# A change to a kernel

A Trainium2 kernel in raw Bass. Each change is traced through the code before it is run; then its result is given, and at the end why.

## The inputs

From the reference program:

~~~python
kernel_name = 'mk_lm_tower_d1_tok_ids256_r4_71a524'
~~~

The reference program's inputs, by name, type and shape:

~~~text
x: int32 [32, 512]
mask_BS_i0_1: int32 [32, 512]
itok_BS_0_299: int32 [32, 512]
L0_tok_skill_w: float32 [21]
L0_tok_skill_b: float32 [21]
L0_tok_att_w: float32 [21]
L0_tok_att_b: float32 [21]
L0_tok_mast_w: float32 [22]
L0_tok_mast_b: float32 [22]
L0_tok_proj_w: float32 [64, 64]
L0_tok_proj_b: float32 [64]
L0_attn_E: float32 [64, 256]
L0_attn_Dx: float32 [256, 64]
L0_attn_Dy: float32 [256, 64]
L0_ffn_gamma: float32 [64]
L0_ffn_beta: float32 [64]
L0_ffn_Wr: float32 [64, 8]
L0_ffn_br: float32 [8]
L0_ffn_W1: float32 [8, 64, 128]
L0_ffn_b1: float32 [8, 128]
L0_ffn_W2: float32 [8, 128, 64]
L0_ffn_b2: float32 [8, 64]
~~~

## The kernel

This version passes the check below. Parts that the changes do not touch are left out, as marked.

~~~python
from contextlib import ExitStack
import numpy as np
import concourse.bass as bass
from concourse import mybir
F32 = mybir.dt.float32
F16 = mybir.dt.float16
BF16 = mybir.dt.bfloat16
I32 = mybir.dt.int32
U32 = mybir.dt.uint32
ALU = mybir.AluOpType
ACT = mybir.ActivationFunctionType
AX_X = mybir.AxisListType.X
P = 128
B, S = 32, 512
C = S // P
J = B * C
D = 64
NS = 256
NK = NS // P
E = 8
HID = 128
NP = E // 2
SKILLS = 75
D3 = 21
NF = 4
PIECES = 3
KF = NF * PIECES * PIECES
DECAY = 0.97
EPS = 1e-5
L1_EPS = 1e-12
RSQRT_SEED = float(0x5F3759DF)
OFF = [0, 512, 896, 1152]
WIDE = [S - P * sc for sc in range(C)]
CAUSAL = OFF[-1] + WIDE[-1]
GROUP = 8
NG = J // GROUP
EXP_MASK = 0x7F800000
N_RES = 23
N_MLP = 14
class Steps:
    def __init__(self, eng, sem, base=0):
        self.eng, self.sem, self.base, self.n = eng, sem, base, 0
    def done(self, instruction):
        instruction.then_inc(self.sem, 1)
        self.n += 1
    def last(self):
        self.eng.wait_ge(self.sem, self.base + self.n)
def wait(eng, sem, value):
    if not isinstance(value, int) or value > 0:
        eng.wait_ge(sem, value)
def program(nc, x, r, skill_w, skill_b, att_w, att_b, mast_w, mast_b, proj_w, proj_b, Ea, Dx, Dy, gamma, beta,
            Wr, br, W1, b1, W2, b2, ident, masks, decays, out):
    with ExitStack() as ctx:
        def sb(name, shape, dt=F32):
            return ctx.enter_context(nc.sbuf_tensor(name, shape, dt))
        def sem(name):
            return ctx.enter_context(nc.semaphore(name))
        def scratch(name, shape, dt):
            return nc.dram_tensor(name, shape, dt, kind="Internal").ap()
        bank = [ctx.enter_context(nc.psum_tensor(f"bank{n}", [P, 512], F32)) for n in range(8)]
# ... lines 61 to 83 left out
        table_r = sb("table_r", [NF, D + NS])
        table_k = sb("table_k", [P, D + NS], BF16)
        dx_sb, dxT = sb("dx_sb", [P, NK, D]), sb("dxT", [D, NS])
        dy_sb, dyT = sb("dy_sb", [P, NK, D]), sb("dyT", [P, NS])
        dy_two = sb("dy_two", [P, NK, 2, D])
        e_sb, eT, e_mean = sb("e_sb", [D, NS]), sb("eT", [P, NK, D]), sb("e_mean", [P, NK])
        gam2, bet = sb("gam2", [P, 1]), sb("bet", [D, 1])
        bet_wide = sb("bet_wide", [D, P])
# ... lines 92 to 117 left out
        def over(array, at, *shape):
            n = int(np.prod(shape))
            flat = array.bitcast(F32)[:, at:at + n]
            return flat.rearrange("p (a b) -> p a b", a=shape[0]) if len(shape) == 2 else flat
        row_u, row_w, row_nz, row_any, row_one, row_d, row_rstd, row_zero = (
            over(skill_rows[0:B, :], n * S, S) for n in range(8))
        parts_flat = feat_parts[:].rearrange("p j n -> p (j n)")
        same_flat = same[:].rearrange("p side n -> p (side n)")
        relu_b = over(parts_flat, 0, NK, S)
        factor = over(same_flat, 0, 2, S)
        xs = over(parts_flat, 2 * S, NK, S)
        pm = over(parts_flat, 9 * S, CAUSAL)
        ub, ub_t = over(same_flat, 2 * S, C, D), over(same_flat, 2 * S + C * D, C, D)
        aT, a_sq, ones_d = sb("aT", [P, 2 * P]), sb("a_sq", [P, 2 * P]), sb("ones_d", [P, 2, 2])
        ys = over(parts_flat, 4 * S, NK, S)
        power = sb("power", [P, C])
        zT_sb = sb("zT_sb", [P, 2 * P])
# ... lines 135 to 147 left out
        tm = over(skill_rows[:], (E + NP) * S, NP, S)
        half, acc = over(parts_flat, 6 * S, 2, S), over(parts_flat, 8 * S, S)
        o_sb = sb("o_sb", [P, C, D])
        ld_x, ld_c, ld_w, ld_w2 = sem("ld_x"), sem("ld_c"), sem("ld_w"), sem("ld_w2")
# ... lines 152 to 164 left out
        parts_in, pe_parts, weights_in = sem("parts_in"), sem("pe_parts"), sem("weights_in")
        dve_set, attn_w_in, dy_in = sem("dve_set"), sem("attn_w_in"), sem("dy_in")
        tok_in = sem("tok_in")
        same_raw, same_in, pe_counts = sem("same_raw"), sem("same_in"), sem("pe_counts")
# ... lines 169 to 173 left out
        factors_in, scales_in = sem("factors_in"), sem("scales_in")
        pe_pre, pe_s, pe_a, pe_y, pe_var, pe_z = (sem("pe_pre"), sem("pe_s"), sem("pe_a"), sem("pe_y"), sem("pe_var"),
                                                  sem("pe_z"))
        pe_xT, pe_lg, pe_hid, pe_zz, pe_wT2, pe_fold = (
# ... lines 178 to 180 left out
        ac_z, pe_zT, ac_zT = sem("ac_z"), sem("pe_zT"), sem("ac_zT")
        dv_x, dv_diag, dv_y, dv_h = sem("dv_x"), sem("dv_diag"), sem("dv_y"), sem("dv_h")
        dv_relu = sem("dv_relu")
        dv_gap, dv_w, dv_tm, dv_out, dv_lg = sem("dv_gap"), sem("dv_w"), sem("dv_tm"), sem("dv_out"), sem("dv_lg")
        dv_var_z = sem("dv_var_z")
        res_steps, mlp_steps = sem("res_steps"), sem("mlp_steps")
        pool_steps = sem("pool_steps")
        dv_passed = sem("dv_passed")
        po_in, po_ub, po_xt, po_xc = sem("po_in"), sem("po_ub"), sem("po_xt"), sem("po_xc")
        po_xl, po_half, po_acc = sem("po_xl"), sem("po_half"), sem("po_acc")
        po_z_scale, po_h_scale = sem("po_z_scale"), sem("po_h_scale")
        mA, mB, zB, az, hA, hB, zA, ly = bank
        n_bank, h_bank, z_bank = [mA, mB], [hA, hB], [zA, zB]
        ly_lg = ly[:, 0:C * PIECES * E]
        ly_w = ly[:, P:2 * P]
        ly_x = ly[:, 256:512].bitcast(F16)
        ly_y = ly[:, 256:512]
        az_zv = az[:, 0:C * D + C]
        feat_bank, h0_bank = [bank[0], bank[6]], [bank[1], bank[7]]
        counts = bank[0][:, :].rearrange("p (j k) -> p j k", k=4)
        def wide(ap, n):
            return ap.unsqueeze(2).to_broadcast([ap.shape[0], ap.shape[1], n])
        def of_half(rows, half):
            chunks = rows.rearrange("p (c n) -> p c n", c=C)
            return chunks[:, 0:C:C - 1] if half == 0 else chunks[:, 1:C - 1]
        def h_of(b):
            return h_all[:, bass.ds(b * C * D, C * D)].rearrange("p (c d) -> p c d", c=C)
        block = ctx.enter_context(nc.Block())
        @block.sync
        def _(sp):
            sp.dma_start(xi[:], x.rearrange("b (c p) -> (b c) p", p=P)).then_inc(ld_x, 16)
            sp.dma_start(ri[:], r.rearrange("b (c p) -> (b c) p", p=P)).then_inc(ld_x, 16)
            sp.dma_start(ident_f[:], ident).then_inc(ld_c, 16)
            sp.dma_start(mask_sb[:], masks).then_inc(ld_c, 16)
            sp.dma_start(dec[:], decays).then_inc(ld_c, 16)
            sp.dma_start(proj_sb[:], proj_w).then_inc(ld_w, 16)
            sp.dma_start(projb[:], proj_b.unsqueeze(0)).then_inc(ld_w, 16)
            sp.wait_ge(zeroed, 1)
            sp.dma_start(s4[0:D3, 0:1], skill_w.unsqueeze(1)).then_inc(ld_w, 16)
            sp.dma_start(s4[D3:2 * D3, 1:2], att_w.unsqueeze(1)).then_inc(ld_w, 16)
            sp.dma_start(s4[2 * D3:D, 2:3], mast_w.unsqueeze(1)).then_inc(ld_w, 16)
            sp.dma_start(s4[0:D3, 3:4], skill_b.unsqueeze(1)).then_inc(ld_w, 16)
            sp.dma_start(s4[D3:2 * D3, 3:4], att_b.unsqueeze(1)).then_inc(ld_w, 16)
# ... lines 224 to 237 left out
            for g in range(PIECES):
                for piece in range(PIECES):
                    row = NF * (PIECES * g + piece)
                    sp.dma_start(table_k[row:row + NF, :], table_d[:, g, :]).then_inc(ld_table, 16)
            sp.wait_ge(updT_in, 1)
            sp.dma_start(upd_d, upd_T[:]).then_inc(st_upd, 16)
# ... lines 244 to 251 left out
            def load_factor(b):
                wait(sp, dv_x, 2 * b)
                row = factor_d[bass.ds(b, 1)].rearrange("o two t -> o (two t)")
                sp.dma_start(factor.rearrange("p two t -> p (two t)"), row.to_broadcast([P, 2 * S]))\
                  .then_inc(ld_factor, 16)
            def store(b):
                sp.wait_ge(dv_out, b + 1)
                sp.dma_start(out[bass.ds(b, 1)].rearrange("o (c p) d -> p (o c) d", p=P), o_sb[:]).then_inc(st_out, 16)
            def spread(b, side):
                sp.wait_ge(ac_wT, b + 1)
                sp.dma_start(w_d[side].rearrange("e (c p) -> (e c) p", c=C), wT[:]).then_inc(st_w, 16)
                sp.wait_ge(st_w, 16 * (b + 1))
                for n in range(2):
                    rows = w_d[side:side + 1].rearrange("o (q two) t -> o two q t", two=2)[:, n]
                    sp.dma_start(wb[side][n * D:(n + 1) * D], rows.to_broadcast([D, NP, S])).then_inc(ld_wb, 16)
            def turn(i, att, rt, done, ahead, side):
                if ahead:
                    load_factor(i + 1)
                if rt:
                    spread(i - 2, side)
                if done:
                    store(i - 4)
# ... lines 274 to 289 left out
        def _(pool):
# ... lines 291 to 300 left out
            def centred_input(b):
                if isinstance(b, int) and b == 0:
                    pool.wait_ge(scales_in, 1)
                    pool.wait_ge(h0_in, NG)
                wait(pool, po_ub, b)
                pool.tensor_tensor(ub_t[:], h_of(b), wide(mean_h0[:, bass.ds(b * C, C)], D), ALU.subtract)\
                    .then_inc(po_in, 1)
            def weighted_input(b):
                wait(pool, pe_a, b)
                pool.wait_ge(po_in, b + 1)
                pool.tensor_tensor(ub[:], ub_t[:], wide(u_scale[:, bass.ds(b * C, C)], D), ALU.mult).then_inc(po_ub, 1)
            def z_scale(b):
                pool.wait_ge(dv_var_z, b + 1)
                pool.tensor_tensor(t_z[:, 3, :], t_z[:, 2, :], power[:], ALU.pow).then_inc(po_z_scale, 1)
            def centred(b):
                pool.wait_ge(dv_h, b + 1)
                wait(pool, po_xc, b)
                pool.tensor_tensor(h_scale[:], t_h[:, 2, :], power[:], ALU.pow).then_inc(po_h_scale, 1)
                pool.tensor_tensor(xc_t[:], h_of(b), wide(h_mean[:], D), ALU.subtract).then_inc(po_xt, 1)
                wait(pool, po_xl, b)
                pool.wait_ge(po_h_scale, b + 1)
                pool.wait_ge(po_xt, b + 1)
                pool.tensor_tensor(xc[:], xc_t[:], wide(h_scale[:], D), ALU.mult).then_inc(po_xc, 1)
            def centred_low(b):
                pool.wait_ge(ac_xh, b + 1)
                pool.tensor_tensor(x_p[:, :, D:2 * D], xc[:], x_p[:, :, 0:D], ALU.subtract).then_inc(po_xl, 1)
            def add_pairs(b, n):
                pool.wait_ge(dv_tm, NP * b + 2 * n + 2)
                wait(pool, po_acc, b)
                pool.tensor_tensor(half[:, n, :], tm[:, 2 * n, :], tm[:, 2 * n + 1, :], ALU.add).then_inc(po_half, 1)
            def add_halves(b):
                pool.wait_ge(po_half, 2 * b + 2)
                wait(pool, pe_fold, b)
                pool.tensor_tensor(acc[:], half[:, 0, :], half[:, 1, :], ALU.add).then_inc(po_acc, 1)
            def turn(i, att, res, rt, mlp, done, ahead, side):
                if res:
                    z_scale(i - 1)
                    centred(i - 1)
                if done:
                    add_pairs(i - 4, 1)
                    add_halves(i - 4)
                if ahead:
                    centred_input(i + 1)
                if res:
                    centred_low(i - 1)
                if ahead:
                    weighted_input(i + 1)
                if mlp:
                    add_pairs(i - 3, 0)
            centred_input(0)
# ... lines 351 to 366 left out
        def _(act):
# ... lines 368 to 378 left out
            def group(g, side):
                act.wait_ge(pe_h0, g + 1)
                act.activation(h_all[:, bass.ds(g * GROUP * D, GROUP * D)], h0_bank[side][:, :], ACT.Copy)\
                   .then_inc(h0_in, 1)
                for n in range(GROUP // 2 - 1):
                    act.wait_ge(pe_g2, (GROUP // 2) * g + n + 1)
                    for k in range(2):
                        pre = bank[2 + n][:, k * NS:(k + 1) * NS]
                        act.activation(pre, pre, ACT.Relu,
                                       accum_out=upd_sum[:, bass.ds(g * GROUP + 2 * n + k, 1)]).then_inc(sum_a, 1)
            with act.Fori(0, NG // 2) as pair:
                group(2 * pair, 0)
                group(2 * pair + 1, 1)
            def off_diagonal(b, sc):
                act.wait_ge(dv_diag, C * b + sc + 1)
                wait(act, pe_a, b)
                act.activation(pm[:, OFF[sc] + P:OFF[sc] + WIDE[sc]], n_bank[sc % 2][:, P:WIDE[sc]], ACT.Copy)\
                   .then_inc(ac_off, 1)
            def attn_T(b):
                act.wait_ge(pe_a, b + 1)
                wait(act, pe_y, NK * b)
                act.activation(aT[:], az[:, 0:2 * P], ACT.Copy).then_inc(ac_aT, 1)
            def attn_square(b):
                wait(act, pe_var, b)
                act.activation(a_sq[:], az[:, 0:2 * P], ACT.Square).then_inc(ac_sq, 1)
            def centred_high(b):
                act.wait_ge(po_xc, b + 1)
                wait(act, pe_xT, b)
                act.activation(x_p[:, :, 0:D], xc[:], ACT.Copy).then_inc(ac_xh, 1)
            def centred_T(b, side):
                act.wait_ge(pe_xT, b + 1)
                wait(act, pe_hid, E * (b - 1))
                act.activation(xT[side][:], ly_x, ACT.Copy).then_inc(ac_xT, 1)
            def gelu(b, e):
                if isinstance(b, int) and b + e == 0:
                    act.wait_ge(weights_in, 1)
                act.wait_ge(pe_hid, E * b + e + 1)
                wait(act, pe_zz, NP * (b - 1) + e // 2 + 1)
                act.activation(hid[:, e, :], h_bank[e % 2][:, :], ACT.Gelu, bias=b1T[:, e:e + 1],
                               scale=w1_scale[:, e:e + 1]).then_inc(ac_gelu, 1)
            def tanh(b):
                act.wait_ge(dv_gap, b + 1)
                act.activation(tanh_g[:], gap[:], ACT.Tanh, scale=0.5).then_inc(ac_tanh, 1)
            def weights_T(b):
                act.wait_ge(pe_wT2, b + 1)
                wait(act, st_w, 16 * b)
                wait(act, dv_tm, NP * (b - 1))
                act.activation(wT[:], ly_w[0:C * E, :], ACT.Copy).then_inc(ac_wT, 1)
            def z_T(b):
                act.wait_ge(pe_zT, b + 1)
                wait(act, pe_z, b)
                act.activation(zT_sb[:], az[:, 0:2 * P], ACT.Copy).then_inc(ac_zT, 1)
            def z_copy(b):
                act.wait_ge(pe_z, b + 1)
                wait(act, dv_h, b)
                act.activation(zv_sb[:], az_zv, ACT.Copy).then_inc(ac_z, 1)
            def turn(i, att, res, rt, mlp, done, ahead, side):
                r, t, k = i - 1, i - 2, i - 3
                if att:
                    off_diagonal(i, 0)
                if mlp:
                    gelu(k, 0)
                if att:
                    off_diagonal(i, 1)
                if mlp:
                    gelu(k, 1)
                if att:
                    off_diagonal(i, 2)
                if mlp:
                    gelu(k, 2)
                    gelu(k, 3)
                if rt:
                    tanh(t)
                if att:
                    attn_T(i)
                    attn_square(i)
                if mlp:
                    gelu(k, 4)
                if res:
                    centred_high(r)
                if rt:
                    weights_T(t)
                if mlp:
                    gelu(k, 5)
                    gelu(k, 6)
                    gelu(k, 7)
                if res:
                    centred_T(r, 1 - side)
                if att:
                    z_T(i)
                    z_copy(i)
# ... lines 470 to 482 left out
        def _(dve):
            s = Steps(dve, dve_set)
            def op(instruction):
                s.done(instruction)
                s.last()
            def rsqrt(y, v, t, chain):
                chain.done(dve.tensor_scalar(y.bitcast(I32), v.bitcast(I32), -0.5, RSQRT_SEED, ALU.mult, ALU.add))
                for _ in range(3):
                    chain.last()
                    chain.done(dve.tensor_tensor(t, y, y, ALU.mult))
                    chain.last()
                    chain.done(dve.scalar_tensor_tensor(t, t, -0.5, v, ALU.mult, ALU.mult))
                    chain.last()
                    chain.done(dve.scalar_tensor_tensor(y, t, 1.5, y, ALU.add, ALU.mult))
            def variance(st, var, t, chain):
                chain.done(dve.tensor_tensor(t, st[:, :, 1], st[:, :, 4], ALU.subtract))
                chain.done(dve.tensor_tensor(var, st[:, :, 2], st[:, :, 5], ALU.add))
                chain.last()
                chain.done(dve.scalar_tensor_tensor(t, t, 0.25, t, ALU.mult, ALU.mult))
                chain.last()
                chain.done(dve.scalar_tensor_tensor(var, var, 1.0 / D, t, ALU.mult, ALU.add))
            def mean(st, m, t, chain):
                chain.done(dve.tensor_tensor(t, st[:, :, 1], st[:, :, 4], ALU.add))
                chain.last()
                chain.done(dve.tensor_scalar(m, t, 0.5, None, ALU.mult))
# ... lines 508 to 510 left out
            dve.wait_ge(ints_f, 2)
            dve.tensor_scalar(skill_row[:], xf[:], float(SKILLS), -1.0, ALU.min, ALU.max).then_inc(rows_ready, 1)
            dve.wait_ge(ld_c, 48)
            dve.tensor_copy(ident_h[:], ident_f[:]).then_inc(ids_ready, 1)
# ... lines 515 to 519 left out
            dve.memset(ones_row[:, NF - 1:NF], 1.0).then_inc(ids_ready, 1)
            dve.memset(table_k[:], 0.0).then_inc(table_zeroed, 1)
            dve.wait_ge(pe_tok_T, 1)
            op(dve.tensor_copy(skill_T[:], bank[1][:, 0:P]))
# ... lines 524 to 546 left out
            def equal(b, side):
                wait(dve, pe_counts, b - 1)
                for sc in range(C):
                    dve.tensor_scalar(same[:, side, sc * (S + P):(sc + 1) * S],
                                      skill_rows[:, bass.ds(b * S + sc * P, WIDE[sc])],
                                      skill_T[:, bass.ds(b * C + sc, 1)], None, ALU.is_equal).then_inc(same_raw, 1)
                dve.wait_ge(same_raw, C * (b + 1))
                own = same[:, side, :].rearrange("p (c w) -> p c w", c=C)[:, :, 0:P]
                dve.tensor_tensor(own, own, upto_b[:].unsqueeze(1).to_broadcast([P, C, P]), ALU.mult)\
                   .then_inc(same_in, 1)
            for q in range(4):
                dve.wait_ge(ld_rows[q], 16)
                n = B // 8
                if q == 0:
                    equal(0, 0)
                    equal(1, 1)
                with dve.Fori(max(1, n * q), n * (q + 1)) as pair:
                    equal(2 * pair, 0)
                    equal(2 * pair + 1, 1)
# ... lines 566 to 570 left out
            op(dve.tensor_copy(attempts[:], counts[:, :, 0]))
            op(dve.tensor_scalar(feat_t[:], attempts[:], 1.0, None, ALU.max))
            op(dve.reciprocal(feat_t[:], feat_t[:]))
            op(dve.tensor_reduce(newton[:], counts[:, :, 1:4], AX_X, ALU.add))
# ... lines 575 to 590 left out
            def features(g, side):
                dve.wait_ge(pe_featT, g + 1)
                dve.tensor_copy(feat_k[:, bass.ds(g * GROUP * P, GROUP * P)], feat_bank[side][:, :].bitcast(BF16))\
                   .then_inc(featT_in, 1)
            def group(g, side):
# ... lines 596 to 600 left out
                for k in range(2):
                    at = g * GROUP + GROUP - 2 + k
                    pre = bank[5][:, k * NS:(k + 1) * NS]
                    dve.tensor_scalar(pre, pre, 0.0, None, ALU.max, ALU.add,
                                      accum_out=upd_sum[:, bass.ds(at, 1)]).then_inc(sum_v, 1)
                dve.wait_ge(h0_bn, GROUP * (g + 1))
# ... lines 607 to 633 left out
            def power_of_two(scale, inverse):
                op(dve.tensor_scalar(scale, scale, 1e-30, None, ALU.max))
                op(dve.tensor_scalar(scale.bitcast(I32), scale.bitcast(I32), EXP_MASK, None, ALU.bitwise_and))
                op(dve.reciprocal(inverse, scale))
# ... lines 638 to 649 left out
            op(dve.memset(ones_d[:], 0.0))
            for half, cols in ((0, (0, 1)), (1, (1, 0))):
                for n, col in enumerate(cols):
                    op(dve.memset(ones_d[half * D:(half + 1) * D, n, col:col + 1], 1.0 / D))
            dve.wait_ge(pe_bias, 1)
            op(dve.tensor_copy(b1T[:], bank[5][:, 16:24]))
# ... lines 656 to 662 left out
            op(dve.tensor_copy(dyT[:], bank[4][:, 0:NS]))
            dve.nop().then_inc(attn_w_in, 1)
            grow = DECAY / L1_EPS
            op(dve.memset(row_zero, 0.0))
# ... lines 667 to 670 left out
            op(dve.tensor_scalar(row_nz, row_u, 0.0, None, ALU.is_gt))
            op(dve.tensor_tensor_scan(row_any, row_nz, row_zero, 0.0, ALU.max, ALU.add))
            op(dve.tensor_copy(row_one[:, 3:S], row_any[:, 0:S - 3]))
            op(dve.tensor_tensor(row_w, row_w, row_one, ALU.max))
            op(dve.tensor_scalar(row_one, row_one, -grow, grow, ALU.mult, ALU.add))
            op(dve.tensor_tensor_scan(row_any, row_one, row_w, 0.0, ALU.mult, ALU.add))
            op(dve.tensor_scalar(row_d[:, 1:S], row_any[:, 0:S - 1], 1.0, DECAY, ALU.min, ALU.mult))
            op(dve.tensor_tensor(row_d, row_d, row_u, ALU.add))
            op(dve.tensor_scalar(row_d, row_d, L1_EPS, None, ALU.max))
            op(dve.reciprocal(row_w, row_d))
            op(dve.tensor_scalar(row_nz, row_w, DECAY, None, ALU.mult))
            dve.tensor_tensor(row_w, row_w, row_rstd, ALU.mult).then_inc(factors_in, 1)
            w1T_ps = bank[6][:, :].rearrange("h (e d) -> h e d", e=E)
            op(dve.tensor_reduce(w1_scale[:], w1T_ps, AX_X, ALU.max, apply_absolute_value=True))
            power_of_two(w1_scale[:], w1_inv[:])
            op(dve.tensor_tensor(w1T[:], w1T_ps, wide(w1_inv[:], D), ALU.mult))
            op(dve.tensor_copy(w1_p[:, 0, :, 0, :], w1T[:]))
            op(dve.tensor_copy(w1_p[:, 0, :, 1, :], w1T[:]))
            op(dve.tensor_tensor(w1_p[:, 1, :, 0, :], w1T[:], w1_p[:, 0, :, 0, :], ALU.subtract))
            dve.tensor_copy(w1_p[:, 1, :, 1, :], w1_p[:, 1, :, 0, :]).then_inc(parts_in, 1)
            def scan(b):
                dve.wait_ge(ld_factor, 16 * (b + 1))
                wait(dve, pe_s, C * b)
                wait(dve, dv_y, 2 * NK * b)
                for k in range(NK):
                    dve.wait_ge(pe_pre, NK * b + k + 1)
                    dve.scalar_tensor_tensor(relu_b[:, k, :], n_bank[k][:, :], 0.0, factor[:, 1, :], ALU.max, ALU.mult)\
                       .then_inc(dv_relu, 1)
                for k in range(NK):
                    dve.wait_ge(dv_relu, NK * b + k + 1)
                    dve.tensor_tensor_scan(xs[:, k, :], factor[:, 0, :], relu_b[:, k, :], 0.0, ALU.mult, ALU.add)\
                       .then_inc(dv_x, 1)
            def diagonal(b, sc):
                dve.wait_ge(pe_s, C * b + sc + 1)
                wait(dve, pe_a, b)
                dve.tensor_tensor(pm[:, OFF[sc]:OFF[sc] + P], n_bank[sc % 2][:, 0:P], causal_f, ALU.mult)\
                   .then_inc(dv_diag, 1)
            def finish(b):
                dve.wait_ge(pe_fold, b + 1)
                wait(dve, st_out, 16 * b)
                dve.tensor_tensor(o_sb[:], ly_y.rearrange("p (c d) -> p c d", c=C), h_of(b), ALU.add)\
                   .then_inc(dv_out, 1)
            def halves(st, t, w, s):
                s.done(dve.tensor_tensor(t, st[:, :, 1], st[:, :, 4], ALU.subtract))
                s.done(dve.tensor_tensor(w, st[:, :, 2], st[:, :, 5], ALU.add))
            def gate(b, half):
                dve.wait_ge(pe_y, 2 * b + half + 1)
                wait(dve, pe_zT, b)
                core = n_bank[half][:, :].rearrange("p (k c n) -> p k c n", k=NK, c=2)
                for k in range(NK):
                    dve.scalar_tensor_tensor(of_half(ys[:, k], half), core[:, k], 0.0, of_half(xs[:, k], half),
                                             ALU.max, ALU.mult).then_inc(dv_y, 1)
            def z_stats(b, s):
                dve.wait_ge(ac_z, b + 1)
                for c in range(C):
                    s.done(dve.bn_stats(st_z[:, c, :], z_sb[:, c, :]))
            def z_halves(b, s):
                s.last()
                halves(st_z, t_z[:, 0, :], t_z[:, 1, :], s)
                s.done(dve.tensor_tensor(eps_a[:], var_a, dec[:, C:2 * C], ALU.add))
            def z_parts(b, s):
                s.last()
                t, w = t_z[:, 0, :], t_z[:, 1, :]
                s.done(dve.scalar_tensor_tensor(t, t, 0.25, t, ALU.mult, ALU.mult))
                s.done(dve.scalar_tensor_tensor(w, w, 1.0 / (D * EPS), eps_a[:], ALU.mult, ALU.add))
            def z_var(b, s):
                s.last()
                dve.scalar_tensor_tensor(t_z[:, 2, :], t_z[:, 1, :], EPS, t_z[:, 0, :], ALU.mult, ALU.add).then_inc(dv_var_z, 1)
            def residual(b, s):
                dve.wait_ge(po_z_scale, b + 1)
                for c in range(C):
                    h = h_all[:, bass.ds(b * C * D + c * D, D)]
                    s.done(dve.scalar_tensor_tensor(h, z_sb[:, c, :], t_z[:, 3, c:c + 1], h, ALU.mult, ALU.add))
            def h_stats(b, s):
                s.last()
                dve.nop().then_inc(dv_passed, 1)
                for c in range(C):
                    s.done(dve.bn_stats(st_h[:, c, :], h_all[:, bass.ds(b * C * D + c * D, D)]))
            def h_halves(b, s):
                s.last()
                wait(dve, po_xc, b)
                halves(st_h, t_h[:, 0, :], t_h[:, 1, :], s)
                s.done(dve.tensor_tensor(t_h[:, 3, :], st_h[:, :, 1], st_h[:, :, 4], ALU.add))
            def h_parts(b, s):
                s.last()
                t, w = t_h[:, 0, :], t_h[:, 1, :]
                s.done(dve.scalar_tensor_tensor(t, t, 0.25, t, ALU.mult, ALU.mult))
                s.done(dve.tensor_scalar(w, w, (1.0 + EPS) / D, EPS * EPS, ALU.mult, ALU.add))
                s.done(dve.tensor_scalar(h_mean[:], t_h[:, 3, :], 0.5, None, ALU.mult))
            def h_var(b, s):
                s.last()
                dve.scalar_tensor_tensor(t_h[:, 2, :], t_h[:, 0, :], 1.0 + EPS, t_h[:, 1, :], ALU.mult, ALU.add)\
                   .then_inc(dv_h, 1)
            def logit_sum(b, s):
                dve.wait_ge(pe_lg, b + 1)
                dve.tensor_reduce(lg[:], ly_lg.rearrange("p (c k e) -> p c e k", c=C, k=PIECES), AX_X, ALU.add)\
                   .then_inc(dv_lg, 1)
            def logit_bias(b, s):
                dve.wait_ge(dv_lg, b + 1)
                s.done(dve.tensor_tensor(lg[:], lg[:], br_sb[:].unsqueeze(1).to_broadcast([P, C, E]), ALU.add))
            def largest(b, s):
                s.last()
                dve.nop().then_inc(dv_passed, 1)
                for c in range(C):
                    s.done(dve.max(top[:, c, :], lg[:, c, :]))
            def which(b, s):
                s.last()
                dve.tensor_tensor(gap[:], top[:, :, 0], top[:, :, 1], ALU.subtract).then_inc(dv_gap, 1)
                for c in range(C):
                    s.done(dve.max_index(top_i[:, c, :], top[:, c, :], lg[:, c, :]))
            def one_hot(b, s):
                s.last()
                iota = dec[:, 2 * C:2 * C + E].unsqueeze(1).to_broadcast([P, C, E])
                for k in range(2):
                    s.done(dve.tensor_tensor(pick[:, k], iota, wide(top_i[:, :, k], E), ALU.is_equal))
            def softmax(b, s):
                dve.wait_ge(ac_tanh, b + 1)
                s.done(dve.tensor_scalar(wgt[:, 0, :], tanh_g[:], 0.5, 0.5, ALU.mult, ALU.add))
                s.done(dve.tensor_scalar(wgt[:, 1, :], tanh_g[:], -0.5, 0.5, ALU.mult, ALU.add))
            def place(b, s):
                s.last()
                s.done(dve.tensor_tensor(pick[:].rearrange("p k c e -> p (k c) e"),
                                         pick[:].rearrange("p k c e -> p (k c) e"),
                                         wide(wgt[:].rearrange("p k c -> p (k c)"), E), ALU.mult))
            def merge(b, s):
                s.last()
                if isinstance(b, int) and b == 0:
                    dve.wait_ge(w_zeroed, 1)
                wait(dve, pe_wT2, b)
                dve.tensor_tensor(w_flat[:, 0:C * E].rearrange("p (e c) -> p c e", c=C), pick[:, 0], pick[:, 1],
                                  ALU.add).then_inc(dv_w, 1)
            def weigh(b, q, side):
                dve.wait_ge(pe_zz, NP * b + q + 1)
                dve.wait_ge(ld_wb, 32 * (b + 1))
                wait(dve, po_half, 2 * (b - 1) + q // 2 + 1)
                dve.scalar_tensor_tensor(tm[:, q, :], z_bank[q % 2][:, :], b2_pair[:, q:q + 1], wb[side][:, q, :],
                                         ALU.add, ALU.mult)\
                   .then_inc(dv_tm, 1)
            def turn(i, att, res, rt, mlp, done, ahead, side):
                r, t, k = i - 1, i - 2, i - 3
                n = Steps(dve, res_steps, N_RES * r)
                m = Steps(dve, mlp_steps, N_MLP * t)
                if res:
                    z_stats(r, n)
                    z_halves(r, n)
                    z_parts(r, n)
                if att:
                    diagonal(i, 0)
                if res:
                    z_var(r, n)
                if rt:
                    logit_sum(t, m)
                    logit_bias(t, m)
                if att:
                    diagonal(i, 1)
                if rt:
                    largest(t, m)
                if res:
                    residual(r, n)
                if att:
                    diagonal(i, 2)
                if res:
                    h_stats(r, n)
                if att:
                    diagonal(i, 3)
                if res:
                    h_halves(r, n)
                    h_parts(r, n)
                    h_var(r, n)
                if rt:
                    which(t, m)
                    one_hot(t, m)
                    softmax(t, m)
                    place(t, m)
                    merge(t, m)
                if mlp:
                    weigh(k, 0, 1 - side)
                    weigh(k, 1, 1 - side)
                if att:
                    gate(i, 0)
                    gate(i, 1)
                if done:
                    finish(i - 4)
                if ahead:
                    scan(i + 1)
                if mlp:
                    weigh(k, 2, 1 - side)
                    weigh(k, 3, 1 - side)
                assert n.n in (0, N_RES) and m.n in (0, N_MLP), (n.n, m.n)
            scan(0)
            op(dve.tensor_scalar(feat_t[:], var_h0[:], 1.0 + EPS, EPS * EPS, ALU.mult, ALU.add))
            rsqrt(u_scale[:], feat_t[:], newton[:], s)
            s.last()
            op(dve.tensor_tensor(u_scale[:].rearrange("p (b c) -> p b c", c=C),
                                 u_scale[:].rearrange("p (b c) -> p b c", c=C),
                                 dec[:, 0:C].unsqueeze(1).to_broadcast([P, B, C]), ALU.mult))
            dve.nop().then_inc(scales_in, 1)
            dve.wait_ge(pe_parts, 1)
            op(dve.tensor_copy(w1k[:, 0].rearrange("p e h -> p (e h)"), bank[2][:, :].bitcast(F16)))
            dve.tensor_copy(w1k[:, 1].rearrange("p e h -> p (e h)"), bank[3][:, :].bitcast(F16)).then_inc(weights_in, 1)
            turn(0, True, False, False, False, False, True, 0)
            turn(1, True, True, False, False, False, True, 1)
            turn(2, True, True, True, False, False, True, 0)
            turn(3, True, True, True, True, False, True, 1)
# ... lines 875 to 884 left out
        def _(pe):
# ... lines 886 to 890 left out
            pe.transpose(bank[2][0:D, 0:D], proj_sb[:], ident_f[0:D, 0:D])
            for k in range(NK):
                last = pe.transpose(bank[2][0:D, D + k * P:D + (k + 1) * P], dx_sb[:, k, :], ident_f[:])
            last.then_inc(pe_wT, 1)
# ... lines 895 to 902 left out
            def count(b, side):
                pe.wait_ge(same_in, b + 1)
                for tc in range(C):
                    for sc in range(tc + 1):
                        at = sc * S + P * tc
                        last = pe.matmul(bank[0][:, bass.ds((b * C + tc) * 4, 4)], same[:, side, at:at + P],
                                         right_parts[:, bass.ds(b * C + sc, 1), :].rearrange("p o k -> p (o k)"),
                                         start=(sc == 0), stop=(sc == tc))
                last.then_inc(pe_counts, 1)
            pe.wait_ge(tok_in, 1)
# ... lines 913 to 915 left out
            def features(g, side):
                wait(pe, featT_in, g - 1)
                for n in range(GROUP):
                    last = pe.transpose(feat_bank[side][:, :].bitcast(BF16)[:, n * P:(n + 1) * P],
                                        feat_parts[:, bass.ds(g * GROUP + n, 1), :].rearrange("p o k -> p (o k)"),
                                        ident_b[:])
                last.then_inc(pe_featT, 1)
            def group(g, side):
                pe.wait_ge(featT_in, g + 1)
                wait(pe, h0_bn, GROUP * (g - 1))
                for n in range(GROUP):
                    last = pe.matmul(h0_bank[side][:, n * D:(n + 1) * D], feat_k[:, bass.ds((g * GROUP + n) * P, P)],
                                     table_k[:, 0:D], start=True, stop=True)
                last.then_inc(pe_h0, 1)
                for n in range(GROUP // 2):
                    if n < GROUP // 2 - 1:
                        wait(pe, sum_a, (GROUP - 2) * g + (2 * n + 2 - (GROUP - 2)) if not isinstance(g, int) or g
                             else 0)
                    else:
                        wait(pe, sum_v, 2 * g)
                    for k in range(2):
                        last = pe.matmul(bank[2 + n][:, k * NS:(k + 1) * NS],
                                         feat_k[:, bass.ds((g * GROUP + 2 * n + k) * P, P)],
                                         table_k[:, D:D + NS], start=True, stop=True)
                    last.then_inc(pe_g2, 1)
            pe.wait_ge(feats_in, 1)
# ... lines 942 to 957 left out
            pe.transpose(bank[1][:, P:2 * P], rstd[:], ident_f[:]).then_inc(pe_updT, 1)
            pe.wait_ge(ld_w2, 16 * 6)
            pe.wait_ge(ld_w3, 16 * 6)
            pe.wait_ge(wide_beta, 1)
            for e in range(E):
                pe.matmul(bank[5][:, e:e + 1], w1_sb[:, e, :], bet[:], start=True, stop=True)
            pe.matmul(bank[5][:, E:2 * E], bet_wide[:], wr_sb[0:D, :], start=True, stop=True)
            pe.transpose(bank[5][:, 16:24], b1_sb[:], ident_f[0:E, 0:E])
            pe.transpose(bank[5][:, 24:24 + NP], b2_sb[:], ident_f[0:NP, 0:NP])
            for k in range(NK):
                pe.transpose(bank[5][:, P + k * D:P + (k + 1) * D], e_sb[:, k * P:(k + 1) * P], ident_f[0:D, 0:D])
            pe.wait_ge(dy_in, 1)
            for k in range(NK):
                pe.transpose(bank[4][:, k * P:(k + 1) * P], dy_two[:, k].rearrange("p two d -> p (two d)"), ident_f[:])
            pe.wait_ge(gammas_in, 1)
            for e in range(E):
                last = pe.transpose(bank[6][:, e * D:(e + 1) * D], w1g[:, e, :], ident_f[0:D, 0:D])
            last.then_inc(pe_bias, 1)
            def update(b):
                for k in range(NK):
                    wait(pe, dv_y, 2 * NK * b + NK * (k - 1))
                    pe.matmul(n_bank[k][:, :], table_k[:, D + k * P:D + (k + 1) * P],
                              feat_k[:, bass.ds(b * S, S)], start=True, stop=True).then_inc(pe_pre, 1)
            def scores(b, sc):
                if sc == 0:
                    pe.wait_ge(dv_x, NK * (b + 1))
                if sc >= 2:
                    pe.wait_ge(dv_diag, C * b + sc - 1)
                    pe.wait_ge(ac_off, (C - 1) * b + sc - 1)
                for k in range(NK):
                    last = pe.matmul(n_bank[sc % 2][:, 0:WIDE[sc]], xs[:, k, sc * P:(sc + 1) * P],
                                     xs[:, k, sc * P:S], start=(k == 0), stop=(k == NK - 1))
                last.then_inc(pe_s, 1)
            def values(b):
                pe.wait_ge(po_ub, b + 1)
                wait(pe, ac_z, b)
                pe.wait_ge(dv_diag, C * (b + 1))
                pe.wait_ge(ac_off, (C - 1) * (b + 1))
                def block(half, sc, cols, first, last):
                    return pe.matmul(az[half * D:(half + 1) * D, cols], ub[:, sc, :], weights(half, sc),
                                     start=first, stop=last)
                def weights(half, sc):
                    rows = pm[:, OFF[sc]:OFF[sc] + WIDE[sc]]
                    if half:
                        return rows[:, P:3 * P] if sc == 0 else rows[:, 0:(3 - sc) * P]
                    if sc == 0:
                        return rows.rearrange("p (c n) -> p c n", n=P)[:, 0:C:C - 1]
                    return rows[:, (3 - sc) * P:(4 - sc) * P]
                two, second = slice(0, 2 * P), slice(P, 2 * P)
                block(0, 0, two, True, False)
                block(1, 0, two, True, False)
                block(0, 1, second, False, False)
                block(1, 1, two, False, False)
                block(0, 2, second, False, False)
                block(1, 2, second, False, True)
                block(0, 3, second, False, True).then_inc(pe_a, 1)
            def y_core(b):
                pe.wait_ge(ac_aT, b + 1)
                if isinstance(b, int) and b == 0:
                    pe.wait_ge(attn_w_in, 1)
                for k in range(NK):
                    for half in range(2):
                        rows = slice(half * D, (half + 1) * D)
                        last = pe.matmul(n_bank[half][:, k * 2 * P:(k + 1) * 2 * P], dyT[rows, k * P:(k + 1) * P],
                                         aT[rows, :], start=True, stop=True)
                        if k == NK - 1:
                            last.then_inc(pe_y, 1)
            def attn_var(b):
                pe.wait_ge(ac_sq, b + 1)
                for n in range(2):
                    last = pe.matmul(az[:, C * D + 2 * n:C * D + 2 * n + 2], a_sq[:, n * P:(n + 1) * P], ones_d[:, n, :],
                                     start=True, stop=True)
                last.then_inc(pe_var, 1)
            def z_out(b):
                pe.wait_ge(dv_y, 2 * NK * (b + 1))
                for k in range(NK):
                    for n in range(2):
                        last = pe.matmul(az[n * D:(n + 1) * D, 0:2 * P], eT[:, k, :],
                                         ys[:, k, n * 2 * P:(n + 1) * 2 * P], start=(k == 0), stop=(k == NK - 1))
                last.then_inc(pe_zT, 1)
            def z_rows(b):
                pe.wait_ge(ac_zT, b + 1)
                for c in range(2):
                    z = az[:, 0:C * D].rearrange("p (n c d) -> p c n d", n=2, c=2)[:, c]
                    last = pe.transpose(z, zT_sb[:, c * P:(c + 1) * P], ident_f[:])
                last.then_inc(pe_z, 1)
            def centred_T(b):
                pe.wait_ge(po_xl, b + 1)
                wait(pe, dv_w, b)
                wait(pe, ac_wT, b)
                wait(pe, dv_out, b - 2)
                for c in range(C):
                    last = pe.transpose(ly_x[:, c * P:(c + 1) * P], x_p[:, c, :], ident_h[:])
                last.then_inc(pe_xT, 1)
            def logits(b, side):
                if isinstance(b, int) and b == 0:
                    pe.wait_ge(weights_in, 1)
                pe.wait_ge(ac_xT, b + 1)
                n = PIECES * E
                for c in range(C):
                    last = pe.matmul(ly[:, c * n:(c + 1) * n], xT[side][:, c * P:(c + 1) * P],
                                     wr_p[:].rearrange("p k e -> p (k e)"), start=True, stop=True)
                last.then_inc(pe_lg, 1)
            def hidden(b, e, side):
                pe.wait_ge(ac_xT, b + 1)
                wait(pe, ac_gelu, E * b + e - 1)
                pe.matmul(h_bank[e % 2][:, :], w1k[:, 0, e, :], xT[side][:], start=True, stop=False)
                pe.matmul(h_bank[e % 2][:, :], w1k[:, 1, e, :], xT[side][:], start=False, stop=True).then_inc(pe_hid, 1)
            def expert_out(b, q):
                pe.wait_ge(ac_gelu, E * b + 2 * q + 2)
                wait(pe, dv_tm, NP * b + q - 1)
                pe.matmul(z_bank[q % 2][0:D, :], w2_sb[:, 2 * q, :], hid[:, 2 * q, :], start=True, stop=True)
                pe.matmul(z_bank[q % 2][D:P, :], w2_sb[:, 2 * q + 1, :], hid[:, 2 * q + 1, :], start=True, stop=True)\
                  .then_inc(pe_zz, 1)
            def weights_T(b):
                pe.wait_ge(dv_w, b + 1)
                wait(pe, dv_out, b - 2)
                pe.transpose(ly_w, w_flat[:], ident_f[:]).then_inc(pe_wT2, 1)
            def fold(b):
                pe.wait_ge(po_acc, b + 1)
                if isinstance(b, int):
                    pe.wait_ge(ac_wT, min(b + 3, B))
                else:
                    pe.wait_ge(ac_wT, b + 3)
                for c in range(C):
                    last = pe.matmul(ly[:, 256 + c * D:256 + (c + 1) * D], acc[:, c * P:(c + 1) * P], fold_f[:],
                                     start=True, stop=True)
                last.then_inc(pe_fold, 1)
            def turn(i, att, res, rt, mlp, done, ahead, side):
                r, t, k = i - 1, i - 2, i - 3
                if att:
                    scores(i, 0)
                if mlp:
                    hidden(k, 0, 1 - side)
                if att:
                    scores(i, 1)
                if mlp:
                    hidden(k, 1, 1 - side)
                if att:
                    scores(i, 2)
                    scores(i, 3)
                if mlp:
                    hidden(k, 2, 1 - side)
                if mlp:
                    hidden(k, 3, 1 - side)
                    hidden(k, 4, 1 - side)
                if att:
                    values(i)
                if mlp:
                    expert_out(k, 0)
                    expert_out(k, 1)
                if rt:
                    weights_T(t)
                if att:
                    y_core(i)
                if mlp:
                    hidden(k, 5, 1 - side)
                if done:
                    fold(i - 4)
                if att:
                    attn_var(i)
                if mlp:
                    hidden(k, 6, 1 - side)
                if ahead:
                    update(i + 1)
                if mlp:
                    hidden(k, 7, 1 - side)
                if res:
                    centred_T(r)
                if att:
                    z_out(i)
                if mlp:
                    expert_out(k, 2)
                    expert_out(k, 3)
                if att:
                    z_rows(i)
                if res:
                    logits(r, 1 - side)
            pe.wait_ge(updT_in, 1)
            update(0)
            pe.wait_ge(parts_in, 1)
            for part in range(2):
                for e in range(E):
                    last = pe.transpose(bank[2 + part][:, :].bitcast(F16)[:, e * P:(e + 1) * P],
# ... lines 1142 to 1156 left out
_INS = ["x", "mask_BS_i0_1", "L0_tok_skill_w", "L0_tok_skill_b", "L0_tok_att_w", "L0_tok_att_b", "L0_tok_mast_w",
        "L0_tok_mast_b", "L0_tok_proj_w", "L0_tok_proj_b", "L0_attn_E", "L0_attn_Dx", "L0_attn_Dy", "L0_ffn_gamma",
        "L0_ffn_beta", "L0_ffn_Wr", "L0_ffn_br", "L0_ffn_W1", "L0_ffn_b1", "L0_ffn_W2", "L0_ffn_b2"]
def constants():
    row, col = np.arange(P)[:, None], np.arange(P)[None, :]
    t = (np.arange(P)[:, None] + P * np.arange(C)[None, :]).astype(np.float64)
    decays = np.concatenate([DECAY ** (-1.0 - t), EPS * DECAY ** (-2.0 * t), np.tile(np.arange(E), (P, 1))], axis=1)
    return {
        "ident": np.eye(P, dtype=np.float32),
        "masks": np.concatenate([row <= col, row < col], axis=1).astype(np.float32),
        "decays": decays.astype(np.float32),
    }
def kernel(**inputs):
# ... lines 1170 to 1174 left out
    for name, a in named:
        arrays[f"in_{name}"] = a
        args.append(nc.dram_tensor(f"in_{name}", a.shape, mybir.dt.from_np(a.dtype), kind="ExternalInput").ap())
    args.append(nc.dram_tensor("out_0", (B, S, D), F32, kind="ExternalOutput").ap())
    program(nc, *args)
    r = _run(nc, [arrays], core_ids=[0])
    return r.results[0]["out_0"]
~~~

## The check

Each version is built for the chip and then run in the instruction-level simulator with its race detector on. The run must end, and the outputs must be finite and agree with the reference within bounds. A version can fail by a data race, a semaphore race, a deadlock, NaN or inf, wrong values, a read of memory that it has not written, or a refusal by the build. The simulator fills memory that was never written with NaN and refuses most reads of bytes that still belong to an earlier tile. The race detector takes semaphore waits and drains, with what follows from them, as order. Queue order serves between TensorE's matmuls and transposes, except in the row-tile case below; on another engine it does not order a compute instruction's write after an earlier compute instruction's read, whatever the distance. It also counts as data races, when nothing orders them, two engines on one PSUM bank and 32-partition quadrant, reads included; two matmuls from different row tiles of one tiling mode into one bank and quadrant; and two Pool instructions in which different Q7 cores both read or both write the same 16 partitions, the cores being counted from each operand's start partition. A wait on an engine's compute instruction covers its earlier compute instructions. Most reads of SBUF or PSUM bytes last written under another tensor's name are refused, padding included.

## Change 1, to the kernel above

~~~diff
--- before.py
+++ after.py
@@ -33,6 +33,7 @@
 WIDE = [S - P * sc for sc in range(C)]
 CAUSAL = OFF[-1] + WIDE[-1]
 GROUP = 8
+FILL = 3
 NG = J // GROUP
 EXP_MASK = 0x7F800000
 N_RES = 23
@@ -200,6 +201,12 @@
         counts = bank[0][:, :].rearrange("p (j k) -> p j k", k=4)
         def wide(ap, n):
             return ap.unsqueeze(2).to_broadcast([ap.shape[0], ap.shape[1], n])
+        def is_fill(b):
+            return isinstance(b, int) and 1 <= b <= FILL
+        def xs_of(b):
+            return half if is_fill(b) and b % 2 else xs
+        def pre_of(b):
+            return z_bank if is_fill(b) else n_bank
         def of_half(rows, half):
             chunks = rows.rearrange("p (c n) -> p c n", c=C)
             return chunks[:, 0:C:C - 1] if half == 0 else chunks[:, 1:C - 1]
@@ -327,6 +334,8 @@
             def add_pairs(b, n):
                 pool.wait_ge(dv_tm, NP * b + 2 * n + 2)
                 wait(pool, po_acc, b)
+                if isinstance(b, int) and b == 0:
+                    pool.wait_ge(dv_y, 2 * NK * (FILL + 1))
                 pool.tensor_tensor(half[:, n, :], tm[:, 2 * n, :], tm[:, 2 * n + 1, :], ALU.add).then_inc(po_half, 1)
             def add_halves(b):
                 pool.wait_ge(po_half, 2 * b + 2)
@@ -688,18 +697,23 @@
             op(dve.tensor_copy(w1_p[:, 0, :, 1, :], w1T[:]))
             op(dve.tensor_tensor(w1_p[:, 1, :, 0, :], w1T[:], w1_p[:, 0, :, 0, :], ALU.subtract))
             dve.tensor_copy(w1_p[:, 1, :, 1, :], w1_p[:, 1, :, 0, :]).then_inc(parts_in, 1)
-            def scan(b):
+            def scan_relu(b):
                 dve.wait_ge(ld_factor, 16 * (b + 1))
-                wait(dve, pe_s, C * b)
-                wait(dve, dv_y, 2 * NK * b)
                 for k in range(NK):
                     dve.wait_ge(pe_pre, NK * b + k + 1)
-                    dve.scalar_tensor_tensor(relu_b[:, k, :], n_bank[k][:, :], 0.0, factor[:, 1, :], ALU.max, ALU.mult)\
-                       .then_inc(dv_relu, 1)
+                    dve.scalar_tensor_tensor(relu_b[:, k, :], pre_of(b)[k][:, :], 0.0, factor[:, 1, :],
+                                             ALU.max, ALU.mult).then_inc(dv_relu, 1)
+            def scan_run(b):
+                used = b - 1 if is_fill(b) else b
+                wait(dve, pe_s, C * used)
+                wait(dve, dv_y, 2 * NK * used)
                 for k in range(NK):
                     dve.wait_ge(dv_relu, NK * b + k + 1)
-                    dve.tensor_tensor_scan(xs[:, k, :], factor[:, 0, :], relu_b[:, k, :], 0.0, ALU.mult, ALU.add)\
+                    dve.tensor_tensor_scan(xs_of(b)[:, k, :], factor[:, 0, :], relu_b[:, k, :], 0.0, ALU.mult, ALU.add)\
                        .then_inc(dv_x, 1)
+            def scan(b):
+                scan_relu(b)
+                scan_run(b)
             def diagonal(b, sc):
                 dve.wait_ge(pe_s, C * b + sc + 1)
                 wait(dve, pe_a, b)
@@ -713,12 +727,12 @@
             def halves(st, t, w, s):
                 s.done(dve.tensor_tensor(t, st[:, :, 1], st[:, :, 4], ALU.subtract))
                 s.done(dve.tensor_tensor(w, st[:, :, 2], st[:, :, 5], ALU.add))
-            def gate(b, half):
-                dve.wait_ge(pe_y, 2 * b + half + 1)
+            def gate(b, n):
+                dve.wait_ge(pe_y, 2 * b + n + 1)
                 wait(dve, pe_zT, b)
-                core = n_bank[half][:, :].rearrange("p (k c n) -> p k c n", k=NK, c=2)
+                core = n_bank[n][:, :].rearrange("p (k c t) -> p k c t", k=NK, c=2)
                 for k in range(NK):
-                    dve.scalar_tensor_tensor(of_half(ys[:, k], half), core[:, k], 0.0, of_half(xs[:, k], half),
+                    dve.scalar_tensor_tensor(of_half(ys[:, k], n), core[:, k], 0.0, of_half(xs_of(b)[:, k], n),
                                              ALU.max, ALU.mult).then_inc(dv_y, 1)
             def z_stats(b, s):
                 dve.wait_ge(ac_z, b + 1)
@@ -810,6 +824,9 @@
                 r, t, k = i - 1, i - 2, i - 3
                 n = Steps(dve, res_steps, N_RES * r)
                 m = Steps(dve, mlp_steps, N_MLP * t)
+                early = is_fill(i + 1)
+                if early:
+                    scan_relu(i + 1)
                 if res:
                     z_stats(r, n)
                     z_halves(r, n)
@@ -846,12 +863,14 @@
                 if mlp:
                     weigh(k, 0, 1 - side)
                     weigh(k, 1, 1 - side)
+                if early:
+                    scan_run(i + 1)
                 if att:
                     gate(i, 0)
                     gate(i, 1)
                 if done:
                     finish(i - 4)
-                if ahead:
+                if ahead and not early:
                     scan(i + 1)
                 if mlp:
                     weigh(k, 2, 1 - side)
@@ -975,18 +994,23 @@
             last.then_inc(pe_bias, 1)
             def update(b):
                 for k in range(NK):
-                    wait(pe, dv_y, 2 * NK * b + NK * (k - 1))
-                    pe.matmul(n_bank[k][:, :], table_k[:, D + k * P:D + (k + 1) * P],
+                    if is_fill(b):
+                        wait(pe, dv_relu, NK * (b - 1))
+                    else:
+                        wait(pe, dv_y, 2 * NK * b + NK * (k - 1))
+                    pe.matmul(pre_of(b)[k][:, :], table_k[:, D + k * P:D + (k + 1) * P],
                               feat_k[:, bass.ds(b * S, S)], start=True, stop=True).then_inc(pe_pre, 1)
             def scores(b, sc):
                 if sc == 0:
                     pe.wait_ge(dv_x, NK * (b + 1))
+                if sc < 2 and is_fill(b):
+                    pe.wait_ge(dv_y, 2 * NK * b + NK * (sc - 1))
                 if sc >= 2:
                     pe.wait_ge(dv_diag, C * b + sc - 1)
                     pe.wait_ge(ac_off, (C - 1) * b + sc - 1)
                 for k in range(NK):
-                    last = pe.matmul(n_bank[sc % 2][:, 0:WIDE[sc]], xs[:, k, sc * P:(sc + 1) * P],
-                                     xs[:, k, sc * P:S], start=(k == 0), stop=(k == NK - 1))
+                    last = pe.matmul(n_bank[sc % 2][:, 0:WIDE[sc]], xs_of(b)[:, k, sc * P:(sc + 1) * P],
+                                     xs_of(b)[:, k, sc * P:S], start=(k == 0), stop=(k == NK - 1))
                 last.then_inc(pe_s, 1)
             def values(b):
                 pe.wait_ge(po_ub, b + 1)
@@ -1085,6 +1109,9 @@
                 last.then_inc(pe_fold, 1)
             def turn(i, att, res, rt, mlp, done, ahead, side):
                 r, t, k = i - 1, i - 2, i - 3
+                early = is_fill(i + 1)
+                if early:
+                    update(i + 1)
                 if att:
                     scores(i, 0)
                 if mlp:
@@ -1118,7 +1145,7 @@
                     attn_var(i)
                 if mlp:
                     hidden(k, 6, 1 - side)
-                if ahead:
+                if ahead and not early:
                     update(i + 1)
                 if mlp:
                     hidden(k, 7, 1 - side)
~~~

### Trace

1. Hunks in order.
- `FILL = 3` is a constant.
- `is_fill`, `xs_of` and `pre_of` are added. Batches 1 and 3 keep their scan in `half` (parts_flat 6S..8S) instead of `xs` (2S..4S). Batches 1 to 3 take the update product in `z_bank` instead of `n_bank`.
- Pool `add_pairs(0, n)` gains a wait on dv_y for 2*2*4 = 16.
- DVE `scan` is split into `scan_relu` (relu_b, factor, pre_of, dv_relu) and `scan_run` (xs_of, dv_x). The pe_s and dv_y waits move to `scan_run`, with `used`.
- `gate` has its argument renamed and reads `xs_of(b)`.
- DVE `turn`: `scan_relu(i+1)` goes to the top and `scan_run(i+1)` before the gates, for i = 0, 1, 2.
- PE `update`: for fill batches the wait becomes `dv_relu, NK * (b - 1)` and the target is `z_bank`.
- PE `scores`: a dv_y wait is added for sc < 2, and the operands come from `xs_of`.
- PE `turn`: `update(i+1)` goes to the top for i = 0, 1, 2.

2. Names. `half` inside `xs_of` is the tensor of the program scope. `for half, cols in` on DVE binds a local of the engine function, and PE's `block(half, ...)` has its own argument. `gate` no longer shadows it. `half` has shape [P, 2, S] and so does `xs` (NK = 2), so slices agree. Both are F32 SBUF, legal for the DVE scan and the PE operands. `scan_run` writes the [P, 2, S] block before `scores` reads it, and the dv_x wait of NK*(b+1) stands between them. Closed.

3. Which banks are in `pre_of`? `mA, mB, zB, az, hA, hB, zA, ly = bank` gives n_bank = banks 0, 1 and z_bank = [bank 6, bank 2]. Thus `update(1)` writes bank 6 with k = 0 and bank 2 with k = 1, all 128 partitions, 512 columns, start=True.

4. Bank 6 before `update(1)`. DVE reads `w1T_ps = bank[6]` in the absolute-max reduction and in the w1T multiply, both inside `op`, which waits. `parts_in` is incremented later. PE has `pe.wait_ge(parts_in, 1)` before its w1_p transposes, which stand before turn 0. Closed by that wait.

5. Bank 2 before `update(1)`. PE transposes w1_p into `bank[2 + part][:, :].bitcast(F16)`, part 0 into bank 2 and part 1 into bank 3, and signals pe_parts. DVE then does `dve.wait_ge(pe_parts, 1)`, followed by `op(dve.tensor_copy(w1k[:, 0]..., bank[2][:, :].bitcast(F16)))` and the copy of bank 3 with weights_in. Does anything keep `update(1)`, k = 1, behind that first copy?
- Its own wait is `wait(pe, dv_relu, NK * (b - 1))` = 2*0 = 0, and `wait` drops a zero.
- It is now the first thing in `turn(0)`, ahead of `scores(0, 0)` with its dv_x wait.
- Even a dv_x wait of 2 would be met by `scan(0)`, which precedes the w1k copies on DVE.
- PE's earlier waits, parts_in among them, are all satisfied before the DVE copy.
- The only printed PE wait on weights_in is in `logits(0)`, in turn 1.
So the matmul into bank 2 and the DVE read of bank 2 are unordered. PE can issue the matmul right behind the transposes, so the bank may even hold the product when DVE copies it into w1k.

6. Was the earlier order different? Before the change, bank 2's first use after the transposes was `expert_out(0, 1)` in turn 3, waiting ac_gelu, and `gelu(0, 0)` waits weights_in. Bank 3's first use is `values(0)`, which waits `dv_diag, C * (b + 1)` = 4. Diagonals come after both w1k copies on DVE, and a wait on a compute instruction covers the engine's earlier compute instructions. Both were ordered; old `update(1)` went to banks 0 and 1. The new early update has no such wait. The lines between the PE transposes and its first turn are left out, so an unseen weights_in wait there cannot be excluded; the one in `logits(0)` suggests none.

7. `update(2)`: the wait is dv_relu 2, which only covers relu of batch 0, while relu(1) reads z_bank and brings the count to 4. Is it overwritten early? PE reaches turn 1 after `z_out(0)`, which waits dv_y 4. Those gates stand on DVE after `scan_relu(1)` in turn 0. The same holds for `update(3)` through `z_out(1)` with dv_y 8. Closed by `pe.wait_ge(dv_y, 2 * NK * (b + 1))`. `expert_out(0, ...)` in turn 3 comes after `z_out(2)`, which covers relu(3).

8. relu_b write after read: `scan_relu(2)` overwrites what `scan_run(1)` read. It waits ld_factor 48, and that load is issued after `wait(sp, dv_x, 4)`, so both scans of batch 1 are done. For batch 4, `load_factor(4)` waits dv_x 8. Closed.

9. xs and half reuse. `scan_run(2)` writes xs, last used by batch 0: pe_s 4 and dv_y 4 cover it. `scan_run(3)` writes half, last used by batch 1: pe_s 8 and dv_y 8. `scan(4)` writes xs, waits pe_s 16 and dv_y 16. Pool writes half for batch 0 only after dv_y 16, which comes after gate(3), itself after pe_y for batch 3 and therefore after its scores. Closed.

10. n_bank under fill scores: `scores(1, 0)` waits dv_y 2 and `scores(1, 1)` waits 4, matching gate(0) on bank 0 and then bank 1. Batch 3 waits 10 and 12. Unfilled `update(4)` waits 14 and 16. All match.

11. Deadlock? In turn 0 DVE's `scan_relu(1)` needs pe_pre 4 from PE's first act in turn 0, and ld_factor 32 after dv_x 2 from `scan(0)`. In turn 3 Pool's `add_pairs(0, 0)` waits dv_y 16; DVE reaches gate(3) after weigh 0 and 1, and weigh 2 needs po_half 0. No cycle.

12. Weighing. Everything except bank 2 closes. The PE write of bank 2 by `update(1)` against the DVE copy of bank 2 into w1k has no order in the printed lines, on any schedule. The Trainium skill's PSUM page makes two engines on one bank and quadrant a collision, and here even the bytes are shared. The forecast is a data race at turn 0, met before any wrong value could reach the output check.

Verdict before the run: it fails with a data race (chance of passing: 6 in 100).

### Result

The version failed with a data race.

~~~text
PsumBankConflict: PSUM bank conflict (core 0): DVE READ(bank2) and the earlier PE WRITE(bank2) both use PSUM bank 2, partitions 0-31, and nothing orders them: the earlier instruction is PE instruction #758 and engine DVE is only synchronized with PE instructions through #756.
Prior Instruction I-3902 :  PE Matmult out=[dt.float32@bank2_set:[[512, 128], [1, 512]]] in=[dt.bfloat16@feat_k_set+512:[[16384, 128], [1, 512]], dt.bfloat16@table_k_set+192:[[320, 128], [1, 128]]] start_tensor_calc=True stop_tensor_calc=True tile_size=(128, 128) tile_position=(0, 0)  update:S[pe_pre]++1
Current Instruction I-2169 : DVE TensorCopy wait:S[pe_parts]>=1 out=[dt.float16@w1k_set:[[2048, 128], [1, 1024]]] in=[dt.float16@bank2_set:[[1024, 128], [1, 1024]]]  update:S[dve_set]++1
~~~

## Trying a fix

Step 5 found this: PE #758 (I-3902, `feat_k` +512, `table_k` +192) is `update(1)`, `k = 1`; DVE I-2169 is the first `w1k` copy, ordered only through PE #756. The bank 2 matmul needs a wait on `weights_in`, which follows both copies; bank 6 has `parts_in`.

~~~diff
--- before.py
+++ after.py
@@ -996,4 +996,6 @@
                 for k in range(NK):
                     if is_fill(b):
+                        if b == 1 and k == 1:
+                            pe.wait_ge(weights_in, 1)
                         wait(pe, dv_relu, NK * (b - 1))
                     else:
~~~

The copy that raises `weights_in` follows the bank 2 copy on DVE, so the wait orders the read before the matmul. The new risk is a deadlock: DVE's printed path to `weights_in` needs `update(0)` and the transposes, both before PE's turn 0, and `scan_relu(1)` comes after it. Later fill batches are ordered through `z_out`. A hidden fault in the reuse of `half` or in a left-out line remains possible, but a pass is likely. Chance of passing: 89 in 100.

The patched version passed the check.

The run confirms that no race remains on bank 2 and that the build and the simulated run end without deadlock; the patched version was not run on a chip. The patch cures the fault and keeps the early update. PE is in order, so `scores(0, 0)` now also stands behind both `w1k` copies. The forecast's placing of PE's turn 0 call rests on left-out lines.

## Why change 1 failed

The checker's rule decides the case: two engines on one PSUM bank and quadrant need an order, reads included. The PSUM page of the Trainium skill states the same hazard for the chip. Before the change, `expert_out(0, 1)` was the first to reuse bank 2, and it was ordered through `gelu(0, 0)`, which waits on `weights_in`. PE's own earlier waits ordered it too: `scores(0, 2)` waits on `dv_diag`, which DVE raises only after both `w1k` copies, and `logits(0)` waits on `weights_in`.

A chip is exposed to harm (not run): the hardware does not arbitrate, an overlap raises PSUM_COLLISION, and a matmul that lands first puts wrong bytes into `w1k`.

The trace in hindsight. The forecast was right, and steps 3 and 5 decided it. Step 5's "signals pe_parts" rests on cut lines; the message confirms DVE's `pe_parts` wait. The result also settles the doubt in step 6 about an unseen `weights_in` wait, since DVE's copy and PE #758 were reported unordered.

The closures in steps 7 to 11 were not reached by the failing run. The patched version keeps the buffers, gates and counts that they examine, and it passed; the one added wait came before those steps and replaced none of their waits.

To carry over. When an access is moved earlier or to another PSUM bank, list the other engines' accesses to that bank in the same quadrants, reads and setup code included. For each, find the wait or chain of waits that orders the two, and check that it is not dropped at the first index.
